# A change to a kernel

A Trainium2 kernel in Tile. Each change is traced through the code before it is run; then its result is given, and at the end why.

## The reference

~~~python
import numpy as np
import jax
import jax.numpy as jnp
def _softmax(x, axis=-1):
    return jax.nn.softmax(x, axis=axis)
def _gelu(x):
    return jax.nn.gelu(x, approximate=True)
def _silu(x):
    return jax.nn.silu(x)
def _sigmoid(x):
    return jax.nn.sigmoid(x)
def _layernorm(x, axis=-1, eps=1e-05):
    m = jnp.mean(x, axis=axis, keepdims=True)
    v = jnp.var(x, axis=axis, keepdims=True)
    return (x - m) / jnp.sqrt(v + eps)
def _scatter_add(tgt, idx, src, axis=0):
    return tgt.at[idx].add(src)
def _segment_sum(src, seg, n):
    return jax.ops.segment_sum(src, seg, n)
kernel_name = 'mk_adaln_d1_jaxref_r4_52f4b9'
def setup_inputs(seed: int=0):
    np.random.seed(seed)
    _w = jnp.asarray
    def _L0_attn_setup():
        import jax, jax.numpy as jnp
        import numpy as np
        EPS = 1e-15
        HEAD_DIM = 32
        PAD_VAL = 1.0
        key = jax.random.key(seed)
        k1, k2, k3, k4 = jax.random.split(key, 4)
        B, N, C = (2, 1024, 512)
        s = 1.0 / np.sqrt(C).astype(np.float32)
        x = jax.random.normal(k1, (B, N, C), jnp.float32)
        w_qkv = jax.random.normal(k2, (3 * C, C), jnp.float32) * s
        w_proj = jax.random.normal(k3, (C, C), jnp.float32) * s
        b_proj = jax.random.normal(k4, (C,), jnp.float32) * 0.01
        return {'x': x, 'w_qkv': w_qkv, 'w_proj': w_proj, 'b_proj': b_proj}
    _L0_attn_in = _L0_attn_setup()
    def _L0_ffn_setup():
        import jax, jax.numpy as jnp
        import numpy as np
        TOP_K = 2
        key = jax.random.key(seed)
        ks = jax.random.split(key, 4)
        G, S, F, E, H = (4, 512, 512, 8, 512)
        return {'x': jax.random.normal(ks[0], (G, S, F), dtype=jnp.float32), 'router_logits': jax.random.normal(ks[1], (F, E), dtype=jnp.float32) * 0.02, 'gating_einsum': jax.random.normal(ks[2], (E, 2, H, F), dtype=jnp.float32) * 0.02, 'linear': jax.random.normal(ks[3], (E, H, F), dtype=jnp.float32) * 0.02, 'per_expert_scale': jnp.ones((E,), dtype=jnp.float32), 'router_scale': jnp.ones((F,), dtype=jnp.float32)}
    _L0_ffn_in = _L0_ffn_setup()
    _L0_c = _w((lambda *s: np.random.randn(*s).astype(np.float32) * 0.05)(2, 512))
    _L0_wmod = _w((lambda *s: np.random.randn(*s).astype(np.float32) * 0.05)(512, 6 * 512) * 512 ** (-0.5))
    _d = {'L0_attn_x': _L0_attn_in['x'], 'L0_attn_w_qkv': _L0_attn_in['w_qkv'], 'L0_attn_w_proj': _L0_attn_in['w_proj'], 'L0_attn_b_proj': _L0_attn_in['b_proj'], 'L0_ffn_router_logits': _L0_ffn_in['router_logits'], 'L0_ffn_gating_einsum': _L0_ffn_in['gating_einsum'], 'L0_ffn_linear': _L0_ffn_in['linear'], 'L0_ffn_per_expert_scale': _L0_ffn_in['per_expert_scale'], 'L0_ffn_router_scale': _L0_ffn_in['router_scale'], 'L0_c': _L0_c, 'L0_wmod': _L0_wmod}
    _x0 = _d['L0_attn_x']
    _d['L0_attn_x'] = jax.random.normal(jax.random.fold_in(jax.random.key(seed), 1), (2, 4096, 512), dtype=_x0.dtype)
    del _x0
    return _d
def reference(L0_attn_x, L0_attn_w_qkv, L0_attn_w_proj, L0_attn_b_proj, L0_ffn_router_logits, L0_ffn_gating_einsum, L0_ffn_linear, L0_ffn_per_expert_scale, L0_ffn_router_scale, L0_c, L0_wmod):
    def _L0_attn_ref(x, w_qkv, w_proj, b_proj):
        import jax, jax.numpy as jnp
        import numpy as np
        EPS = 1e-15
        HEAD_DIM = 32
        PAD_VAL = 1.0
        B, N, C = x.shape
        d = HEAD_DIM
        h = C // d
        qkv = (x @ w_qkv.T).reshape(B, N, 3, C)
        q, k, v = (qkv[:, :, 0], qkv[:, :, 1], qkv[:, :, 2])
        def to_heads(t):
            return t.reshape(B, N, h, d).transpose(0, 2, 3, 1)
        q = jax.nn.relu(to_heads(q))
        k = jax.nn.relu(to_heads(k))
        v = to_heads(v)
        v_pad = jnp.pad(v, ((0, 0), (0, 0), (0, 1), (0, 0)), constant_values=PAD_VAL)
        vk = jnp.einsum('bhen,bhdn->bhed', v_pad, k)
        out = jnp.einsum('bhed,bhdn->bhen', vk, q)
        out = out[:, :, :-1] / (out[:, :, -1:] + EPS)
        out = out.reshape(B, C, N).transpose(0, 2, 1)
        return out @ w_proj.T + b_proj
    def _L0_ffn_ref(x, router_logits, gating_einsum, linear, per_expert_scale, router_scale):
        import jax, jax.numpy as jnp
        import numpy as np
        TOP_K = 2
        G, S, F = x.shape
        E = router_logits.shape[-1]
        H = linear.shape[1]
        k = TOP_K
        dtype = x.dtype
        var = jnp.mean(jnp.square(x.astype(jnp.float32)), axis=-1, keepdims=True)
        router_input = x * jax.lax.rsqrt(var + 1e-06).astype(dtype)
        root_size = jax.lax.rsqrt(jnp.array(F, dtype=dtype))
        router_input = router_input * root_size * router_scale.astype(dtype)
        logits = jnp.einsum('gsd,de->gse', router_input, router_logits.astype(dtype))
        logits32 = logits.astype(jnp.float32)
        probs = jax.nn.softmax(logits32, axis=-1)
        _, choices = jax.lax.approx_max_k(logits32, k=k)
        indicator = jax.nn.one_hot(choices, E, dtype=probs.dtype).sum(axis=-2)
        renorm = jnp.sum(indicator * probs, axis=-1, keepdims=True)
        renorm = jnp.where(renorm > 0.0, renorm, 1.0)
        weights = probs / renorm
        x_flat = x.reshape((-1, F))
        batch_size = G * S
        choices_flat = choices.ravel()
        xs_order = choices_flat.argsort()
        xs_reverse_argsort = xs_order.argsort()
        xs_indices = jnp.repeat(jnp.arange(batch_size), k)[xs_order]
        sorted_xs = x_flat[xs_indices, :]
        choices_oh = jax.nn.one_hot(choices, num_classes=E, dtype=jnp.int32)
        tokens_per_expert = jnp.sum(choices_oh, axis=(0, 1, 2))
        combine_weights = (choices_oh.astype(jnp.float32) * jnp.expand_dims(weights, axis=2)).sum(axis=-1).astype(weights.dtype)
        w_gate = jnp.transpose(gating_einsum, (0, 3, 1, 2)).reshape(E, F, 2 * H)
        gate_out = jax.lax.ragged_dot(sorted_xs, w_gate.astype(dtype), group_sizes=tokens_per_expert)
        gate_out = gate_out.reshape(gate_out.shape[0], 2, H)
        activation = jax.nn.gelu(gate_out[:, 0, :]) * gate_out[:, 1, :]
        expert_outputs = jax.lax.ragged_dot(activation, linear.astype(dtype), group_sizes=tokens_per_expert)
        expert_indices = jnp.repeat(jnp.arange(E), tokens_per_expert, total_repeat_length=expert_outputs.shape[0])
        expert_outputs = expert_outputs * per_expert_scale.astype(expert_outputs.dtype)[expert_indices, None]
        out = expert_outputs[xs_reverse_argsort].reshape((G, S, k, -1))
        out = jnp.einsum('blkd,blk->bld', out, combine_weights, preferred_element_type=out.dtype)
        return out
    x = L0_attn_x
    mod = (_silu(L0_c) @ L0_wmod).reshape(L0_c.shape[0], 6, 1, -1)
    sa, ca, ga, sb, cb, gb = (mod[:, 0], mod[:, 1], mod[:, 2], mod[:, 3], mod[:, 4], mod[:, 5])
    ga = (2 * (ga >= 0) - 1) * jnp.maximum(jnp.abs(ga), 0.25)
    gb = (2 * (gb >= 0) - 1) * jnp.maximum(jnp.abs(gb), 0.25)
    h = _layernorm(x, axis=-1) * (1 + ca) + sa
    x = x + ga * _L0_attn_ref(h, L0_attn_w_qkv, L0_attn_w_proj, L0_attn_b_proj)
    h = _layernorm(x, axis=-1) * (1 + cb) + sb
    x = x + gb * _L0_ffn_ref(h, L0_ffn_router_logits, L0_ffn_gating_einsum, L0_ffn_linear, L0_ffn_per_expert_scale, L0_ffn_router_scale)
    return x
_drawn_inputs = setup_inputs
def setup_inputs(seed=0):
    import zlib
    import numpy as np
    out = dict(_drawn_inputs(seed))
    spreads = {'L0_ffn_per_expert_scale': (1.0, 0.6), 'L0_ffn_router_scale': (1.0, 0.6)}
    factors = {'L0_attn_w_qkv': 8.0,
     'L0_attn_w_proj': 7.993,
     'L0_attn_b_proj': 8.0,
     'L0_ffn_router_logits': 6.807,
     'L0_ffn_gating_einsum': 5.853,
     'L0_ffn_linear': 5.858,
     'L0_c': 4.628,
     'L0_wmod': 4.646}
    for name, (base, spread) in spreads.items():
        noise = np.random.default_rng([zlib.crc32(name.encode()), seed]).standard_normal(out[name].shape)
        drawn = base * np.exp(spread * noise) if base else spread * noise
        out[name] = jnp.asarray(drawn.astype(out[name].dtype))
    for name, factor in factors.items():
        out[name] = (out[name] * factor).astype(out[name].dtype)
    return out
~~~

## The kernel

This version passes the check below. Parts that the changes do not touch are left out, as marked.

~~~python
from contextlib import ExitStack
import concourse.bass as bass
import concourse.tile as tile
from concourse import mybir
from concourse.bass import IndirectOffsetOnAxis
from concourse.masks import make_identity
from concourse._compat import with_exitstack
FP = mybir.dt.float32
I32 = mybir.dt.int32
AF = mybir.ActivationFunctionType
ALU = mybir.AluOpType
AX = mybir.AxisListType
# ... lines 13 to 15 left out
B, N, C = 2, 4096, 512
# ... lines 17 to 62 left out
):
# ... lines 64 to 141 left out
    def load_x(b, i):
        r0 = b * N + i * TB
        xt = ap.tile([P, NT, C], FP, tag="x", name=f"x_{b}_{i}", bufs=2)
        nc.sync.dma_start(
            out=xt, in_=x[r0 : r0 + TB, :].rearrange("(p t) c -> p t c", t=NT)
        )
        xin[(b, i)] = xt
# ... lines 149 to 241 left out
    GA, SB, CB, GB, BG = range(5)
# ... lines 243 to 427 left out
    batch_rows = {}
    def batch_row(n, b):
        tag = f"row{n}"
        t = (ap if n == BG else bp).tile([P, C], FP, tag=tag, name=f"{tag}_{b}")
        spread(n, b, t)
        batch_rows[n] = t
    def later_rows():
# ... lines 435 to 437 left out
        keep_row(BG, bgr)
        batch_row(BG, 0)
# ... lines 440 to 445 left out
        padi = ap.tile([P, TB], I32, tag="xh", name="padi", bufs=8)
        nc.gpsimd.iota(padi, pattern=[[1, TB]], base=NTOK, channel_multiplier=0)
        padm = temp("padm")[:, 0:2, :].rearrange("p a (j s) -> p (a j) s", s=2)
        nc.gpsimd.memset(padm, 0.0)
        nc.vector.tensor_copy(padm[:, :, 0].bitcast(I32), padi)
        nc.sync.dma_start(
            out=map_d[0 : P * TB, :].rearrange("(p j) s -> p (j s)", j=TB),
            in_=padm.rearrange("p j s -> p (j s)"),
        )
        nc.sync.dma_start(
            out=map_d[E * CAP : E * CAP + TB, :].rearrange("(o j) s -> o (j s)", o=1),
            in_=padm[0:1].rearrange("p j s -> p (j s)"),
        )
        zeros = temp("zeros").rearrange("p t c -> p (t c)")
        nc.gpsimd.memset(zeros, 0.0)
        for dst in (h2_d, out):
            nc.sync.dma_start(
                out=dst[NTOK : NTOK + TB, :].rearrange("(p t) c -> p (t c)", t=NT),
                in_=zeros,
            )
    def weight_sums():
        jobs = []
        for e in range(E):
            rows = slice(e * P, (e + 1) * P)
            for m in range(2):
                src = wgate[rows, m * 4 * KH * QN : (m + 1) * 4 * KH * QN]
                r0 = (2 * e + m) * P
                jobs.append((src, wgsum_d[r0 : r0 + P, :], True))
            jobs.append((wlin[rows, :], wlsum_d[rows, :], False))
        def load(n):
            raw = temp(f"wraw_{n}")
            nc.sync.dma_start(out=raw.rearrange("p q n -> p (q n)"), in_=jobs[n][0])
            return raw
        ready = [load(0), load(1)]
        yield
        for n, (_, dst, left) in enumerate(jobs):
            raw = ready.pop(0)
            a, b, c, d = (raw[:, q, :] for q in range(4))
            if left:
                steps = (
                    (c, d, c, ALU.add), (d, a, d, ALU.subtract),
                    (a, c, a, ALU.subtract), (b, b, a, ALU.subtract),
                )
            else:
                steps = (
                    (a, d, a, ALU.subtract), (d, c, d, ALU.subtract),
                    (c, c, a, ALU.subtract), (b, b, c, ALU.subtract),
                )
            for to, one, two, op in steps:
                nc.gpsimd.tensor_tensor(to, one, two, op)
            nc.sync.dma_start(out=dst, in_=raw.rearrange("p q n -> p (q n)"))
            if n + 2 < len(jobs):
                ready.append(load(n + 2))
            yield
    q_d = dram.tile([B * NBLK * P, NT * C], FP, tag="qd", name="q_d")
    xb_d = dram.tile([NTOK, C], FP, tag="xbd", name="xb_d")
    xl = bp.tile([P, B * NBLK * NT, EX], FP, tag="xl", name="xl")
    prepared = {}
    def prepare(b, i):
        xt = xin[(b, i)]
        name = f"{b}_{i}"
        s6 = ap.tile([P, NT, nc.vector.BN_STATS_DIM], FP, tag="bn6", name=f"bn6_{name}", bufs=2)
        mv = ap.tile([P, NT, 2], FP, tag="mv", name=f"mv_{name}", bufs=4)
        shift = ap.tile([P, NT], FP, tag="shift", name=f"shift_{name}", bufs=2)
        for t in range(NT):
            tc.keep_in_program_order(nc.vector.bn_stats(s6[:, t, :], xt[:, t, :]))
            nc.vector.bn_aggr(mv[:, t, :], s6[:, t, :])
        nc.scalar.activation(mv[:, :, 1], mv[:, :, 1], AF.Sqrt, bias=eps_ln)
        nc.vector.reciprocal(mv[:, :, 1], mv[:, :, 1])
        t0 = (b * NBLK + i) * NT
        nc.vector.tensor_scalar(xl[:, t0 : t0 + NT, E], mv[:, :, 0], -1.0, None, ALU.mult)
        nc.vector.tensor_tensor(shift, xl[:, t0 : t0 + NT, E], mv[:, :, 1], ALU.mult)
        xh = []
        for t in range(NT):
            h = row("xh", f"xh_{b}_{i}_{t}", 8, ap)
            nc.scalar.activation(
                h, xt[:, t, :], AF.Identity, bias=shift[:, t : t + 1], scale=mv[:, t, 1:2]
            )
            xh.append(h)
        prepared[(b, i)] = (xh, mv)
# ... lines 526 to 532 stand in the diff
        )
    turned = {}
    def turned_sums(b, i):
        xT = xturn.pop((b, i))
        if b:
            xs = a0.tile([P, KC, TB], FP, tag="tmp", name=f"xs_{b}_{i}", bufs=2)
        else:
            xs = a0.tile([P, KC - 1, TB], FP, tag="xs", name=f"xs_{b}_{i}")
        s7, s6, s3 = (xs[:, n].rearrange("p (k n) -> p k n", k=KH) for n in range(3))
        x00, x01 = xT[:, 0:KH, 0:QN], xT[:, KH:, 0:QN]
        x10, x11 = xT[:, 0:KH, QN:], xT[:, KH:, QN:]
        nc.gpsimd.tensor_tensor(s7, x00, x10, ALU.subtract)
        nc.gpsimd.tensor_tensor(x10, x10, x11, ALU.add)
        nc.gpsimd.tensor_tensor(s6, x10, x00, ALU.subtract)
        nc.gpsimd.tensor_tensor(s3, x01, s6, ALU.subtract)
        turned[(b, i)] = {1: x00, 2: x01, 3: s3, 4: x11, 5: x10, 6: s6, 7: s7}
    def first(b, i, acc, ksum):
        xh, mv = prepared.pop((b, i))
        xs = turned.pop((b, i))
        ks, qs = {}, {}
        out_of = (ks, qs)
        tile0 = (b * NBLK + i) * NT
        alone = b == 0 and i == 0
        def banks_of(m, c):
            n = c if alone else m
            tags = ("one", "two") if alone or c == 0 else ("two", "one")
            return [place(n, tag, f"p{m}{tag}_{b}_{i}_{c}") for tag in tags]
        def lane(m, c):
            one, two = banks_of(m, c)
            at = E if m else 0
            top, low = slice(0, QN), slice(QN, C)
            for t in (c, c + 2):
                if m:
                    out_of[m][t] = row("qo", f"q_{b}_{i}_{t}", 4, ap)
                else:
                    out_of[m][t] = row("k", f"k_{b}_{i}_{t}", 4, ap)
            upper_t, lower_t = out_of[m][c], out_of[m][c + 2]
            def product(s, to):
                f = forms[m, s]
                a = at - (AHEAD.get(s, 0) if m else 0)
                for k in range(KH):
                    nc.tensor.matmul(
                        to[:, a : a + f.shape[2]], xs[s][:, k, c * P : (c + 1) * P],
                        f[:, k, :],
                        start=(k == 0 and s in (1, 2, 7)), stop=(k == KH - 1 and s in (2, 4, 3)),
                        skip_group_check=True,
                    )
            def keep(t, cols, src, new):
                to = out_of[m][t][:, cols]
                nc.vector.scalar_tensor_tensor(
                    to, src[:, at : at + QN], mv[:, t, 1:2],
                    bias[m, b][:, cols] if new else to, ALU.mult, ALU.add,
                )
            def logits(t, src, c0, new):
                to = xl[:, tile0 + t, 0:E]
                if new:
                    nc.vector.tensor_copy(to, src[:, c0 : c0 + E])
                else:
                    nc.vector.tensor_tensor(to, src[:, c0 : c0 + E], to, ALU.add)
            behind = at + QN
            for s in ORDER:
                to = two if s in (2, 7, 4) else one
                product(s, to)
                if s == 1:
                    keep(c, top, to, True)
                    if m:
                        logits(c, to, 0, True)
                elif s == 2:
                    keep(c, top, to, False)
                    if m:
                        logits(c, to, behind, False)
                elif s == 6:
                    keep(c + 2, top, to, True)
                elif s == 7:
                    keep(c + 2, low, to, True)
                elif s == 5:
                    keep(c + 2, low, to, False)
                    if m:
                        logits(c + 2, to, behind, True)
                elif s == 4:
# ... lines 613 to 617 left out
                yield
# ... lines 619 to 633 left out
        ):
            going = [lane(*l) for l in lanes]
            for n, s in enumerate(ORDER):
                for g in going:
                    next(g)
                if n == len(ORDER) - 1:
                    for g in going:
                        next(g, None)
                yield
        for g in range(KC):
# ... lines 644 to 653 left out
            yield
# ... lines 655 to 726 left out
    def load_xb(b, i):
        r0 = b * N + i * TB
        xt = bk.tile([P, NT, C], FP, tag="xb", name=f"xb_{b}_{i}", bufs=2)
        nc.sync.dma_start(
            out=xt, in_=xb_d[r0 : r0 + TB, :].rearrange("(p t) c -> p t c", t=NT)
        )
        xatt[(b, i)] = xt
    tokens = {}
    def attend(b, i, kall, gm):
        r0 = b * N + i * TB
        xt = xatt[(b, i)]
# ... lines 738 to 746 left out
        lm, var, _ = tokens[group_of[blk][0]]
        j0 = (blk - group_of[blk][0]) * NT
        def weigh(t):
# ... lines 750 to 752 left out
            tc.keep_in_program_order(nc.vector.tensor_tensor(qk, qt, kall, ALU.mult))
# ... lines 754 to 774 left out
        def project(t):
# ... lines 776 to 785 left out
            nc.vector.tensor_tensor(
                xt[:, t, :], po[:, C // 2 : C // 2 + C], xt[:, t, :], ALU.add
# ... lines 788 to 792 left out
            nc.scalar.activation(
                sq, xt[:, t, :], AF.Square, bias=lm[:, j, E : E + 1],
                accum_out=var[:, j : j + 1],
            )
        for step in range(NT + 2):
# ... lines 798 to 805 left out
            if step == NT + 1:
                nc.scalar.dma_start(
                    out=out[r0 : r0 + TB, :].rearrange("(p t) c -> p t c", t=NT), in_=xt
                )
            yield
    def second_norm(b, i):
        xt = xatt.pop((b, i))
# ... lines 813 to 821 left out
        for step in range(NT + 2):
            if step < NT:
                j = j0 + step
                nc.vector.scalar_tensor_tensor(
                    h2[:, step, :], xt[:, step, :], lm[:, j, E : E + 1], batch_rows[CB],
                    ALU.add, ALU.mult,
                )
                nc.vector.scalar_tensor_tensor(
                    h2[:, step, :], h2[:, step, :], var[:, j : j + 1], batch_rows[SB],
# ... lines 831 to 845 left out
            yield
# ... lines 847 to 932 left out
            return got
        def over_k(a):
            return a.unsqueeze(1).to_broadcast([P, TOPK, nt * E])
        pk = chosen(over_k(pr.rearrange("p t e -> p (t e)")), "pk")
        ren = tl([P, nt], "ren")
        nc.vector.tensor_tensor(ren, pk[:, 0], pk[:, 1], ALU.add)
        bad = tl([P, nt], "bad")
        nc.vector.tensor_scalar(bad, ren, 0.0, None, ALU.is_le)
        nc.vector.tensor_tensor(ren, ren, bad, ALU.max)
        nc.vector.reciprocal(ren, ren)
        prod = tl([P, TOPK * nt, E], "prod")
        nc.vector.tensor_tensor(
            prod,
            oh.rearrange("p k t e -> p (k t) e"),
            pes_sb.unsqueeze(1).to_broadcast([P, TOPK * nt, E]),
            ALU.mult,
        )
        sc = tl([P, TOPK, nt], "sc")
        nc.vector.tensor_reduce(sc.rearrange("p k t -> p (k t)"), prod, AX.X, ALU.add)
        nc.vector.tensor_tensor(
            pk, pk, ren.unsqueeze(1).to_broadcast([P, TOPK, nt]), ALU.mult
        )
        pair = tl([P, TOPK, nt, 2], "pair", 3)
        nc.vector.tensor_tensor(pair[:, :, :, 1], pk, sc, ALU.mult)
        nc.vector.tensor_scalar(
            pair[:, :, :, 0].bitcast(I32), iota_tok[:, :, 0:nt], float(blk * TB), None, ALU.add
        )
        rank = chosen(over_k(prk), "rank")
        slot = tl([P, TOPK, nt], "slot", 3, I32)
        nc.vector.scalar_tensor_tensor(slot, idx, float(CAP), rank, ALU.mult, ALU.add)
        for k in range(TOPK):
            for t in range(nt):
                ins = nc.gpsimd.indirect_dma_start(
                    out=map_d,
                    out_offset=IndirectOffsetOnAxis(ap=slot[:, k, t : t + 1], axis=0),
                    in_=pair[:, k, t, :],
                    in_offset=None,
                )
                tc.declare_no_dep(ins.ins, group="slots", reason="disjoint slots")
                tc.add_to_no_dep_group("slots", ins.ins)
                scatters.append(ins.ins)
    order = [(b, i) for b in range(B) for i in range(NBLK)]
    group_of = {}
    for n in range(len(order)):
        alone = n % NBLK >= NBLK - 2
        group_of[n] = [n] if alone else [n - n % 2, n - n % 2 + 1]
    sums = {}
    SEVEN = 7
    FIRST_STEPS = 2 * SEVEN + KC
    def firsts():
        wsums = weight_sums()
        mod_columns(1)
        scaled(0, mean_all(0, 0))
        mod_columns(0)
        fixed_rows(0)
        turned_sums(0, 0)
        prepare(0, 0)
        for m in (2, 3, 5):
            load_mod(m)
        for n, (b, i) in enumerate(order):
            if i == 0:
                sums[b] = (
                    ap.tile([P, KC, C], FP, tag="acc", name=f"acc_{b}"),
                    ap.tile([P, C], FP, tag="ksum", name=f"ksum_{b}"),
                )
            steps = first(b, i, *sums[b])
            done = 0
            if n == 0:
                for _ in range(SEVEN):
                    next(steps)
                    yield
                fixed_rows(1)
                mean = mean_row(1, 0)
                mod_row(4)
                load_wot()
                router_columns()
                scaled(1, mean)
                for _ in range(SEVEN):
                    next(steps)
                    yield
# ... lines 1013 to 1019 stand in the diff
                b1, i1 = order[n + 1]
                if b1:
                    turned_sums(b1, i1)
# ... lines 1023 to 1035 stand in the diff
                elif n and done in (0, SEVEN, 2 * SEVEN):
                    next(wsums, None)
                if done == 2 * SEVEN:
                    if n and n + 2 < len(order):
                        load_turned(*order[n + 2])
                    if n + 1 < NBLK:
                        turned_sums(*order[n + 1])
                    if n == NBLK - 1:
                        fetch_forms()
# ... lines 1045 to 1050 stand in the diff
        load_xb(b, 0)
        for n in range(2):
            load_q(b, n)
        for i in range(NBLK + 1):
            going = []
            if i < NBLK:
                going.append(attend(b, i, *merged))
            if i:
                going.append(second_norm(b, i - 1))
            for _ in range(NT + 2):
                for g in going:
                    next(g)
                yield
    def totals(name):
        ps = bank(f"ptot_{name}")
        nc.tensor.matmul(ps[:, 0:E], ones, count["cum"], start=True, stop=True)
        tot = lists.tile([P, E], FP, tag=f"tot_{name}", name=f"tot_{name}")
        nc.vector.tensor_copy(tot, ps[:, 0:E])
        return tot
    iota_p = iota([P, 1], [[0, 1]], 1, "iota_p", lists)
    tri = iota([P, E, E], [[1, E], [-1, E]], 0, "tri", lists)
    nc.vector.tensor_scalar(tri, tri, 0.0, None, ALU.is_ge)
    def units_of(mt, count, width, name):
        most = CAP // width
        marks = iota([P, most], [[width, most]], 0, "marks" + name, mt)
        below = mt.tile([P, E, most], FP, tag="below", name="below" + name)
        nc.vector.tensor_tensor(
            below,
            marks.unsqueeze(1).to_broadcast([P, E, most]),
            count.unsqueeze(2).to_broadcast([P, E, most]),
            ALU.is_lt,
        )
        n = mt.tile([P, E], FP, tag="n" + name, name="n" + name)
        nc.vector.tensor_reduce(n, below, AX.X, ALU.add)
        return n
    def first_units(mt, n, length, name):
        def meta(shape, tag):
            return mt.tile(shape, FP, tag=tag + name, name=tag + name)
        upto = meta([P, E, E], "upto")
        nc.vector.tensor_tensor(upto, tri, n.unsqueeze(1).to_broadcast([P, E, E]), ALU.mult)
        ends = meta([P, E], "ends")
        nc.vector.tensor_reduce(ends, upto, AX.X, ALU.add)
        iota_j = iota([P, length], [[1, length]], 0, "iota_j" + name, mt)
        ends_j = ends.unsqueeze(1).to_broadcast([P, length, E])
        past = meta([P, length, E], "past")
        nc.vector.tensor_tensor(
            past, ends_j, iota_j.unsqueeze(2).to_broadcast([P, length, E]), ALU.is_le
        )
        ej = meta([P, length], "ej")
        nc.vector.tensor_reduce(ej, past, AX.X, ALU.add)
        nc.vector.tensor_tensor(past, past, ends_j, ALU.mult)
        lj = meta([P, length], "lj")
        nc.vector.tensor_reduce(lj, past, AX.X, ALU.max)
        nc.vector.tensor_tensor(lj, iota_j, lj, ALU.subtract)
        used = lists.tile([P, E], FP, tag="used" + name, name="used" + name)
        nc.vector.tensor_tensor(used, ends, n, ALU.subtract)
        nc.vector.tensor_scalar(used, used, float(length), None, ALU.min)
        nc.vector.scalar_tensor_tensor(used, ends, float(length), used, ALU.min, ALU.subtract)
        return ej, lj, used, ends
    def behind(mt, ej, lj, skip, length, name):
        own = mt.tile([P, length, E], FP, tag="own" + name, name="own" + name)
        nc.vector.tensor_tensor(
            own,
            ej.unsqueeze(2).to_broadcast([P, length, E]),
            iota_e.unsqueeze(1).to_broadcast([P, length, E]),
            ALU.is_equal,
        )
        nc.vector.tensor_tensor(
            own, own, skip.unsqueeze(1).to_broadcast([P, length, E]), ALU.mult
        )
        past = mt.tile([P, length], FP, tag="skipped" + name, name="skipped" + name)
        nc.vector.tensor_reduce(past, own, AX.X, ALU.add)
        nc.vector.tensor_tensor(lj, lj, past, ALU.add)
    def at_padding(mt, ej, lj, length, name):
        there = mt.tile([P, length], FP, tag="there" + name, name="there" + name)
        nc.vector.tensor_scalar(there, ej, E - 0.5, None, ALU.is_lt)
        nc.vector.tensor_tensor(lj, lj, there, ALU.mult)
    def rows(mt, ej, lj, length, width, name):
        at = mt.tile([P, length], FP, tag="at" + name, name="at" + name)
        nc.vector.scalar_tensor_tensor(at, ej, float(CAP // width), lj, ALU.mult, ALU.add)
# ... lines 1131 to 1174 left out
    def late_lists(mt):
# ... lines 1176 to 1178 left out
        ej, lj, used, _ = first_units(mt, n, NLATE, "l")
# ... lines 1180 to 1182 left out
        yield
# ... lines 1184 to 1187 left out
        ej, lj, _, ends = first_units(mt, ns, NSMALL, "s")
# ... lines 1189 to 1263 left out
    def seven(name, left, right, quarters):
# ... lines 1265 to 1281 left out
        yield
        u2 = plus("part", m1, product(6))
        yield
        p5 = product(5)
        u4 = plus("part", u2, p5)
        yield
        u3 = plus("part", u2, product(7))
        c11 = plus("quar", u3, p5)
        yield
        c00 = plus("quar", m1, product(2))
        yield
        c01 = plus("quar", u4, product(3))
        yield
# ... lines 1295 to 1320 left out
    def turn_big(j):
        xg = head.pop(j)
        xT = ew.tile([P, KC, TB], FP, tag="xT", name=f"xT_{j}", bufs=1)
        for k in range(KC):
            pt = psum["t"].tile([P, TB], FP, tag="tr", name=f"px_{j}_{k}")
            for t in range(NT):
# ... lines 1327 to 1329 left out
                if NEARLY <= j <= NEARLY + 1:
                    tc.keep_in_program_order(ins)
# ... lines 1332 to 1342 left out
    def gate_big(j, m):
# ... lines 1344 to 1347 left out
        yield from seven(
# ... lines 1349 to 1372 left out
    def linear_big(j):
        a, w = acts.pop(j), lin_w.pop(j)
        quarters = []
        yield from seven(
# ... lines 1377 to 1388 left out
    def block(j):
# ... lines 1390 to 1392 left out
        yield from gate_big(j, 0)
        if more:
            fetch_gate(j + 1, 0)
        yield
        yield from gate_big(j, 1)
# ... lines 1398 to 1401 left out
        yield
        if more:
            turn_big(j + 1)
        yield
        yield from linear_big(j)
        if more:
            fetch_lin(j + 1)
        yield
# ... lines 1410 to 1464 left out
    def smalls(count):
        for j in range(count + 1):
# ... lines 1467 to 1470 left out
            yield
# ... lines 1472 to 1477 left out
            yield
    def in_turn(one, count_one, other, count_other, to_end=True):
        done = 0
        for n in range(1, count_one + 1):
            next(one, None)
            while done < count_other * n // count_one:
                next(other, None)
                done += 1
        for g in (other, one)[: 1 + to_end]:
            for _ in g:
                pass
    def second_passes():
        yield from seconds(0)
# ... lines 1491 to 1495 left out
    for _ in range(per_batch):
        next(a)
    in_turn(a, per_batch - FIRST_STEPS, second_passes(), (NBLK + 1) * (NT + 2) + 1)
    z = seconds(1)
    next(z)
# ... lines 1501 to 1517 left out
    def blocks(j0, j1):
        for j in range(j0, j1):
            yield from block(j)
# ... lines 1521 to 1526 left out
    next(small_lists)
    fetch_big_map(NEARLY)
    fetch_big_rows(NEARLY)
    for _ in small_lists:
        pass
# ... lines 1532 to 1534 left out
    for _ in early:
        pass
# ... lines 1537 to 1599 left out
~~~

## The check

Each version is built for the chip and then run in the instruction-level simulator with its race detector on. The run must end, and the outputs must be finite and agree with the reference within bounds. A version can fail by a data race, a semaphore race, a deadlock, NaN or inf, wrong values, a read of memory that it has not written, or a refusal by the build. The simulator fills memory that was never written with NaN and refuses most reads of bytes that still belong to an earlier tile. Tile gives a tile its slot at its first write; tiles of one tag take their slots in the order in which the code first writes them, while other ready work may be reordered; a deadlock over slots is found when the kernel is built.

## Change 1, to the kernel above

~~~diff
--- before.py
+++ after.py
@@ -526,7 +526,10 @@
     def residual(b, i):
         xt = xin.pop((b, i))
         for t in range(NT):
-            nc.vector.tensor_tensor(xt[:, t, :], xt[:, t, :], batch_rows[BG], ALU.add)
+            tc.keep_in_program_order(
+                nc.vector.tensor_tensor(xt[:, t, :], xt[:, t, :], batch_rows[BG], ALU.add)
+            )
+            yield
         r0 = b * N + i * TB
         nc.sync.dma_start(
             out=xb_d[r0 : r0 + TB, :].rearrange("(p t) c -> p t c", t=NT), in_=xt
@@ -1013,7 +1016,8 @@
                 done = 2 * SEVEN
                 load_turned(*order[2])
                 later_rows()
-                residual(0, 0)
+                for _ in residual(0, 0):
+                    pass
             if n + 2 < len(order):
                 load_x(*order[n + 2])
             if n + 1 < len(order):
@@ -1023,13 +1027,15 @@
                 prepare(b1, i1)
                 if i1 == 0:
                     batch_row(BG, b1)
-                residual(b1, i1)
+                adding = residual(b1, i1)
             if n == 0:
                 padding()
             if n == 1:
                 for p in range(2):
                     scaled_later(p)
             while done < FIRST_STEPS:
+                if n == 0 or done % 3 == 1:
+                    next(adding, None)
                 if n == 0 and done == 2 * SEVEN:
                     for _ in range(4):
                         next(wsums, None)
@@ -1045,6 +1051,8 @@
                 next(steps)
                 done += 1
                 yield
+            for _ in adding:
+                pass
             next(steps, None)
     def seconds(b):
         merged = merge(b, *sums.pop(b))
~~~

### Trace

1. The diff, hunk by hunk.
 - `residual` becomes a generator. Each of the NT adds on `xt` (tag "x", pool `ap`, bufs=2) is wrapped in `tc.keep_in_program_order` and followed by a `yield`. The store to `xb_d` follows the last yield.
 - In the n == 0 block, `residual(0, 0)` is drained by a `for` loop.
 - `residual(b1, i1)` is now only created, as `adding`. It is advanced inside the `while` at every step for n == 0, and otherwise where `done % 3 == 1`.
 - After the `while`, `adding` is drained, before `next(steps, None)`.
 - No new tile, tag, PSUM bank or manual semaphore appears.

2. Does every residual run to its store, and how many advances does it get? With KC = 4, FIRST_STEPS = 2·7 + 4 = 18. NT is in left-out lines; P·NT = TB, and TB = 512 with P = 128 would give NT = 4, so a full run needs five advances: four adds, then the store.
 - n = 0: `done` starts at 14, so `done` = 14, 15, 16, 17 gives four advances, which are the four adds. The drain issues the store.
 - n = 1: `done` = 1, 4, 7, 10, 13, 16 gives six advances. The adds fall at 1, 4, 7, 10, the store at 13, and the sixth returns None by its default.
 - n = 14 is the same, for order[15].
 - n = 15: `n + 1 < len(order)` is false, so `adding` is still the exhausted generator of trip 14. `next(adding, None)` returns None and the drain is empty.
 For any other NT the drain still finishes the work. The name is bound on trip 0, before its first use in the `while`.

3. Is the two-slot "x" ring still respected? `load_x(*order[n + 2])` in trip n first writes the slot that x_n held. The accessors of x_n are `bn_stats` and the `Identity` activations in `prepare`, then the adds and the store.
 - Trip 0: `for _ in residual(0, 0)` drains before `load_x(*order[2])`, so all readers of x_0 stand earlier in the code.
 - Trip 1: `load_x(*order[3])` reuses the slot of x_1, whose residual was drained at the end of trip 0.
 - Trip 13: `load_x(*order[15])` reuses the slot of x_13, drained at the end of trip 12.
 No add on an older tile is traced after a newer tile's first write to its slot. The store's read is an access that Tile tracks, so the load's DMA waits for it. The drain before `next(steps, None)` closes this.

4. The body now runs late, so `xin.pop((b, i))` and `batch_rows[BG]` are looked up late. Could either find another tile?
 - `prepare(b1, i1)` reads `xin[(b, i)]` without popping, before `adding` is created. `load_x` puts in only key n+2. The pop therefore finds x_{n+1}.
 - `batch_row(BG, b1)` replaces the row when i1 == 0. If NBLK is 8 (4096/512), that is trip 7. Residual (0, 7) was created in trip 6 and drained there, so all batch 0 adds read the batch 0 row.
 - Residual (1, 0) is created after the replacement and reads the new one. For n = 0, `later_rows()` has set the BG row before the first residual starts.
 The row's slot is in the same position: its last batch 0 reader is traced before `spread` writes the batch 1 row, whatever the pool's buffer count.

5. The add overwrites `xt` in place. Does anything still need the unmodified x? `prepare` for the same block issues `bn_stats` on VectorE and the `Identity` activations on ScalarE before `adding` exists. `first` works from `prepared`, `turned`, `mv` and `bias`, and in its printed lines never from `xt`. Tile records the write-after-read between the activations and the adds, and its generated semaphores order ScalarE with VectorE. The operands are the same fp32 SBUF slices as before, and each add is elementwise over its own t, so spreading them changes no value.

6. Can the delayed store reach `xb_d` after its reader? The reader is `load_xb`, called from `seconds(b)`.
 - `seconds(0)` starts inside `in_turn`, after `per_batch` calls of `next(a)`. Its definition is left out; 18 yields for each of 8 blocks would make 144, which leaves `firsts` at the last yield of trip 7, with batch 0's stores traced by the end of trip 6.
 - `z = seconds(1)` comes after `in_turn` has taken `per_batch - FIRST_STEPS` further steps, to the last yield of trip 14 on the same count. There the final drain has not run yet. By step 2, though, the store of order[15] fell at `done` = 13 of that trip, so it precedes every batch 1 read even if the generator rests at that yield.
 `xb_d` comes from `dram.tile`, so Tile tracks its read after write. The Trainium skill's DMA page says two DMAs are ordered only by a wait on the first one's completion; the dependency between store and load supplies it.

7. Could the new ordering edges close a cycle? The kept VectorE instructions are now `bn_stats`, the residual adds, and the `qk` product in `attend`. An add needs the load of its x tile, the BG row, and the earlier reads of that tile; all are traced before it. A following `bn_stats` on x_{n+2} needs `load_x(n+2)`, which needs the slot of x_n, whose last accesses precede it as in step 3. The `qk` products in the second pass read data produced earlier in the trace. Every edge touching the adds therefore points from earlier code to later code, as do the releases of the "x" slots, so likely no cycle forms. The wrapper receives a VectorE instruction, the same form as the printed `qk` line.

8. Control flow in the `while`: the new `if` stands ahead of `if n == 0 and done == 2 * SEVEN`, so the `elif n and done in (...)` still pairs with that one, and `wsums` advances as before. The other caller, trip 0, drains its generator rather than dropping it. Both call sites in the diff iterate it.

9. Weighing. The slot ring, the late lookups, the in-place overwrite, the DRAM read-back and the added order all close on printed lines. The riskiest new access is the late add and store on the "x" tile, against `load_x` into its slot. `for _ in adding: pass` at the end of each trip closes it, as it stands before the next trip's `load_x`. The forecast is that this version builds, runs to the end and gives the same values.

Verdict before the run: it passes the check (chance of passing: 93 in 100).

### Result

The version passed the check. It also gave the right result on a Trainium2 chip.

## Why change 1 passed

A near version produced NaN or inf:

~~~text
NonfiniteError: xb_d_184 has 262144 nan elements, 100%
~~~

From that version to this one:

~~~diff
--- before.py
+++ after.py
@@ -1052,4 +1052,6 @@
                 done += 1
                 yield
+            for _ in adding:
+                pass
             next(steps, None)
     def seconds(b):
~~~

The weakest place is trip 0. `done` starts at `2 * SEVEN` = 14 and the loop ends at `FIRST_STEPS` = 18, so `next(adding, None)` runs four times, for `done` = 14, 15, 16 and 17. TB·C in the message is 262144, and C = 512 gives TB = 512; with 128 partitions NT is 4. Four advances perform four adds, and each stops at a `yield`. The store to `xb_d` lies behind the fourth yield and needs a fifth advance. The loop `for _ in adding:` after the `while` supplies it.

The near version lacks only that loop. In trip 1 the name `adding` is rebound to the generator of the next block, and the old one is dropped before its store. Rows of order[1], 512 × 512 = 262144 elements, are then never written, and `load_xb` reads the simulator's NaN fill: "262144 nan elements, 100%". The message names `xb_d` and the size, not the block; that it is order[1] follows from the count, since every later trip that makes a generator has six advances and needs five. The deciding rule comes from the code: a Python generator traces nothing past the yield where it is left. The earlier kernel called `residual` as a plain function, so its store was always traced.

The trace in hindsight. The forecast was right. Step 2 decided it: "four advances, which are the four adds. The drain issues the store." The near run confirms that count.

Step 6 is false in "There the final drain has not run yet." `in_turn` is called with `to_end=True`, so `(other, one)[: 1 + to_end]` takes both generators and exhausts `a`; if `a` is `firsts()`, all of trips 14 and 15 are over before `z = seconds(1)`. The conclusion there survives.

Step 6 also rests on the left-out definitions of `a` and `per_batch`, and step 2 on NT, which the message's 262144 supports. Step 9 guards the slot ring with the drain, whereas the near run shows a dropped store. The pass settles the doubts about slots and cycles for this build.

To carry over. When a helper becomes a generator advanced from a loop, count its advances on the shortest trip, and check that a drain reaches the statements after its last yield before the name is rebound.
